# A change to a kernel

A Trainium2 kernel in raw Bass. Each change is traced through the code before it is run; then its result is given, and at the end why.

## The inputs

From the reference program:

~~~python
kernel_name = 'mk_sandwich_d1_jaxref_r8_1c7572'
~~~

The reference program's inputs, by name, type and shape:

~~~text
L0_attn_hidden_states: float32 [2, 1024, 128]
L0_attn_W_basis: float32 [64, 128]
L0_attn_W_v: float32 [128, 128]
L0_attn_b_v: float32 [128]
L0_attn_W_o: float32 [128, 128]
L0_attn_b_o: float32 [128]
L0_ffn_gate_w: float32 [64, 128]
L0_ffn_gate_bias: float32 [64]
L0_ffn_Wg: float32 [64, 88, 128]
L0_ffn_Wu: float32 [64, 88, 128]
L0_ffn_Wd: float32 [64, 128, 88]
L0_ffn_Sg: float32 [176, 128]
L0_ffn_Su: float32 [176, 128]
L0_ffn_Sd: float32 [128, 176]
~~~

## The kernel

This version passes the check below. Parts that the changes do not touch are left out, as marked.

~~~python
from contextlib import ExitStack
import numpy as np
import concourse.bass as bass
from concourse import mybir
F32 = mybir.dt.float32
F32R = mybir.dt.float32r
BF16 = mybir.dt.bfloat16
I32 = mybir.dt.int32
U32 = mybir.dt.uint32
ACT = mybir.ActivationFunctionType
ALU = mybir.AluOpType
AX = mybir.AxisListType
P = 128
EXPERTS = 64
GROUPS = 8
TOP_GROUPS = 4
ROUTED_SCALE = 2.5
EPS = 1e-5
MASKED = -1e30
TAKEN = -3e38
NO_SCORE = 3e38
PACK = 8
PER_CHUNK = P // PACK
def build(nc, x, w_basis_t, w_v, b_v, w_o_t, b_o, gate_w_t, gate_bias, w_experts, w_shared_up,
          w_shared_down, out):
    batches, seq, C = x.shape
    R = w_basis_t.shape[1]
    TILES = batches * seq // P
    QUADS = TILES // 4
    QPB = seq // 512
    TPB = seq // P
    ROUNDS, SETS = w_experts.shape[0], w_experts.shape[1]
    SHARED, _, TWO_S = w_shared_up.shape
    SROWS = TWO_S // 2
    REST = SHARED * SROWS - P
    GATE_AT = 64
    assert SHARED == 2 and SROWS <= P and 0 < REST <= GATE_AT
    SCALE = 1.0 / float(R) ** 0.5
    E = EXPERTS
    GE = E // GROUPS
    assert C == P and QPB == 2 and SETS * PER_CHUNK == E and QUADS == 4
    SPARSE = (0, 1)
    DENSE = (2, 3)
    ST = 4 * len(SPARSE)
    CHOSEN = TOP_GROUPS * GE // 4
    HID = ROUNDS * PACK
# ... lines 47 to 50 left out
    BURST_AFTER = 4
# ... lines 52 to 58 left out
    with ExitStack() as ctx:
# ... lines 60 to 62 left out
        def sb(name, shape, dt=F32):
            return ctx.enter_context(nc.sbuf_tensor(name, shape, dt))
        def sem(name):
            return ctx.enter_context(nc.semaphore(name))
# ... lines 67 to 94 left out
        weights = sb("weights", [P, ST, E])
        place = sb("place", [P, ST, E])
        chosen = sb("chosen", [P, ST, CHOSEN])
        slots = sb("slots", [P, ST, CHOSEN], U32)
        pair_w = sb("pair_w", [P, ST, CHOSEN])
        found = sb("found", [P, CHOSEN, E])
# ... lines 101 to 149 left out
        sel_f = sb_early("sel_f", [P, SETS, PER_CHUNK, PACK])
# ... lines 151 to 158 left out
        marks = sb_early("marks", [P, ST, E], BF16)
        before = sb_early("before", [P, P], BF16)
        ones = sb_early("ones", [P, P], BF16)
        tile_before = sb_early("tile_before", [E, E], BF16)
        through = sb_early("through", [E, E], BF16)
        factor = sb_early("factor", [E, 2], BF16)
        tile_no = sb_early("tile_no", [E, P])
        tile_start = sb_early("tile_start", [E, ST])
        over = sb_early("over", [E, ST])
# ... lines 168 to 174 stand in the diff
        pair_g = sb("pair_g", [P, 2, UNIT_TILES, HID])
        pair_h = sb("pair_h", [P, 2, UNIT_TILES, HID])
        pair_ht = sb("pair_ht", [HID, 2, 2 * P])
        pair_out = sb("pair_out", [P, 4, UNIT_TILES, C])
        picked = sb("picked", [P, 3, CHOSEN, C])
        total = sb("total", [P, 2, C])
# ... lines 181 to 188 left out
        s_pool = sem("pool_step")
# ... lines 190 to 269 left out
        s_unit = sem("unit_table_psum")
        s_tab = sem("unit_table_ready")
        s_ysh = sem("shared_y_kept")
# ... lines 273 to 279 stand in the diff
        s_pgu = sem("pair_gate_up_psum")
        s_pg = sem("pair_gated")
        s_ph = sem("pair_hidden_ready")
        s_php = sem("pair_hidden_t_psum")
        s_pht = sem("pair_hidden_t_ready")
        s_pdn = sem("pair_down_psum")
        s_po = sem("pair_out_ready")
# ... lines 287 to 292 stand in the diff
        def stage(name):
            if name[0] in "ACNT" and len(name) == 3:
                return name[0], int(name[1]), int(name[2])
            return name[0], int(name[1:]), 0
        def stages(names):
            return [stage(name) for name in names.split()]
        PE_ORDER = stages(
# ... lines 300 to 325 stand in the diff
        TURNS = [(q, 2 * r + h) for q, r in ROWS for h in range(1 + (4 * (q % QPB) + r) // 4)]
        def turns_through(row):
            return sum(4 * q + n // 2 <= row for q, n in TURNS)
# ... lines 329 to 334 left out
        def rows_before(q, r):
            mine = rows_bank(q, r)
            own = range(mine, mine + 1 + q % QPB)
            found = [k for k, (p, n) in enumerate(ROWS[:4 * q + r])
                     if rows_bank(p, n) in own or rows_bank(p, n) + p % QPB in own]
            return found[-1] + 1 if found else 0
        def keys_of(q):
            return 4 * (q % QPB) + 4
        def stage_before(at, kinds):
            found = [st for st in PE_ORDER[:at] if st[0] in kinds]
            return found[-1] if found else None
# ... lines 346 to 349 left out
        def turn_of(q, n):
            tiles = min(4, 4 * (q % QPB) + n // 2 + 1 - 4 * (n % 2))
            first = 4 * (n % 2)
            return (ps[:, turn_bank(q, n), 0:P * tiles],
                    exp_t[:, n // 2 % 2, first:first + tiles, :].rearrange("p j n -> p (j n)"))
# ... lines 355 to 375 left out
        PER_ROUND = len(DENSE) * SETS
        ALL_STEPS = STEPS0 + ROUNDS * PER_ROUND
# ... lines 378 to 380 left out
        WD = 2 * P
        def gate_bank(k):
            return 4 if k % 2 == 0 else 2
        LAST_S = ALL_STEPS - PER_ROUND
# ... lines 385 to 387 left out
        UNITS = [(q, 0, 4) for q in DENSE[:-1]] + [(DENSE[-1], lo, 2) for lo in (0, 2)]
# ... lines 389 to 391 left out
            return (1, 0, 7)[u]
        PE_TAIL = stages(
            "Z0 D0 Z1 D1 Z2 D2 Z3 D3 Z4 D4 Z5 D5 Z6 D6 Z7 D7 Z8 T0 D8 Z9 D9 Z10 D10 Z11 D11 T1 "
# ... lines 395 to 401 stand in the diff
        )
        POOL_TAIL = stages("Y0 ")
        def acc_bank(q):
# ... lines 405 to 407 left out
        def step_of(r, k):
            return r * PER_ROUND + STEPS0 + k
# ... lines 410 to 427 left out
        ROUND_STEPS = [(r, k) for r in range(1, ROUNDS - 1) for k in range(PER_ROUND)]
        COMBINE_AT = {(BURST_AFTER + 1) * PER_ROUND + 7 + 5 * t: t for t in range(ST - 1)}
        FINISH_AT = {at + 1: t for at, t in COMBINE_AT.items()}
        block = ctx.enter_context(nc.Block())
        @block.sync
        def _(sp):
            for n in range(2):
                sp.dma_start(x_sb[:, n, :], x_tiles[:, n, :]).then_inc(s_x0[n], 16)
            for half in range(2):
                sp.dma_start(wb_sb[:, R * half:R * half + R], w_basis_t).then_inc(s_wb, 16)
            def load_quad(q):
                sp.dma_start(x_sb[:, 4 * q:4 * q + 4, :],
                             x_tiles[:, 4 * q:4 * q + 4, :]).then_inc(s_x[q], 16)
            load_quad(1)
            sp.dma_start(gw_sb[:], gate_w_t).then_inc(s_gwl, 16)
            sp.dma_start(gb_sb[:], gate_bias.to_broadcast([P, E])).then_inc(s_gwl, 16)
            load_quad(2)
            load_quad(3)
            own = P - SROWS
            ups = [w_shared_up[c].rearrange("h (g n) -> h g n", g=2) for c in range(SHARED)]
            full = sh_raw[:, 0, 0:WD].rearrange("p (g n) -> p g n", g=2)
            sp.dma_start(full[:, :, 0:SROWS], ups[0]).then_inc(s_shl, 16)
            sp.dma_start(full[:, :, SROWS:P], ups[1][:, :, 0:own]).then_inc(s_shl, 16)
            sp.dma_start(sh_raw[0:SROWS, 0, WD:WD + P], w_shared_down[0]).then_inc(s_shl, 16)
            sp.dma_start(sh_raw[SROWS:P, 0, WD:WD + P],
                         w_shared_down[1, 0:own]).then_inc(s_shl, 16)
            sp.dma_start(sh_raw[:, 1, 0:REST], ups[1][:, 1, own:SROWS]).then_inc(s_shl, 16)
            sp.dma_start(sh_raw[:, 1, GATE_AT:GATE_AT + REST],
                         ups[1][:, 0, own:SROWS]).then_inc(s_shl, 16)
            sp.dma_start(sh_raw[0:REST, 1, WD:WD + P],
                         w_shared_down[1, own:SROWS]).then_inc(s_shl, 16)
            for c in range(SETS):
                sp.dma_start(w_raw[:, c, :], w_experts[0, c]).then_inc(s_wl[c], 16)
            sp.wait_ge(s_zero, 1)
            for n in range(PAIR_TILES // 8):
                sp.dma_start(pair_x[8 * P * n:8 * P * n + 8 * P].rearrange("(p a) c -> p (a c)", a=8),
# ... lines 464 to 480 stand in the diff
                sp.dma_start(pair_in[:, g % 4],
                             pair_x[4 * P * g:4 * P * g + 4 * P].rearrange("(t p) c -> p t c", p=P)
                             ).then_inc(s_pin[g % 4], 16)
            def reload(r, c):
                n = (r - 1) * SETS + c
                sp.wait_ge(s_whi, n + 1)
                wait_w_lo(sp, n)
                sp.wait_ge(s_down, last_user(n) + 1)
                sp.dma_start(w_raw[:, c, :], w_experts[r, c]).then_inc(s_wl[c], 16)
            for r in range(1, BURST_AFTER + 2):
                for c in range(SETS):
                    if (r, c) == (BURST_AFTER + 1, SETS - 1):
                        load_late(len(late))
                        for t in range(ST):
                            sp.wait_ge(s_scat[t], 16 * CHOSEN)
# ... lines 496 to 498 left out
                    if (r, c) == (1, 0):
                        sp.wait_ge(s_fill, 16 * (PAIR_TILES // 8))
                        sp.wait_ge(s_rw, SETS * len(DENSE))
                        sp.wait_ge(s_tab, 1)
                        sp.wait_ge(s_ysh, 2)
                        sp.wait_ge(s_down, last_user(0) + 1)
                        sp.wait_ge(s_slots, ST)
                    load_late(3)
            load_pairs(4)
            for u in range(BURST):
# ... lines 509 to 511 left out
                sp.wait_ge(s_po, u + 1)
                sp.dma_start(pair_y[2 * P * u:2 * P * u + 2 * P].rearrange("(t p) c -> p t c", p=P),
                             pair_out[:, u % 4]).then_inc(s_ps[u % 4], 16)
            for r in range(BURST_AFTER + 2, ROUNDS):
                for c in range(SETS):
                    reload(r, c)
            for t in range(ST):
                sp.wait_ge(s_fy, t + 1)
                sp.dma_start(out_tiles[:, t, :], x_sb[:, t, :]).then_inc(s_out, 16)
            for u, (q, first, n) in enumerate(UNITS):
                for t in range(4 * q + first, 4 * q + first + n, n if u + 1 < len(UNITS) else 1):
                    tiles = slice(t, t + (n if u + 1 < len(UNITS) else 1))
                    sp.wait_ge(s_y, u + 1 + t - (4 * q + first))
                    sp.dma_start(out_tiles[:, tiles, :], x_sb[:, tiles, :]).then_inc(s_out, 16)
            sp.wait_ge(s_out, 16 * (ST + len(UNITS) + UNITS[-1][2] - 1))
        @block.gpsimd
        def _(pool):
            g = nc.gpsimd
            steps = [0]
            def link(ins):
                steps[0] += 1
                ins.then_inc(s_pool, 1)
                pool.wait_ge(s_pool, steps[0])
# ... lines 535 to 540 left out
            link(g.memset(vals[:, :, C:C + 4], (EPS * C) ** 0.5))
            g.affine_select(out=ident[:], in_=ident[:], compare_op=ALU.not_equal, fill=1.0, base=0,
                            pattern=[[-1, P]], channel_multiplier=1)
            link(g.affine_select(out=mask_f[:], in_=mask_f[:], compare_op=ALU.is_ge,
                            fill=MASKED, base=0, pattern=[[-1, P]], channel_multiplier=1))
# ... lines 546 to 548 left out
            def make_select():
                link(g.memset(sel_f[:], 0.0))
                for base in (0, -E):
                    link(g.affine_select(out=sel_f[:], in_=sel_f[:], compare_op=ALU.not_equal,
                                         fill=ROUTED_SCALE, base=base, channel_multiplier=1,
                                         pattern=[[-PER_CHUNK, SETS], [-1, PER_CHUNK], [0, PACK]]))
                g.tensor_copy(sel[:], sel_f[:].rearrange("p c e k -> p c (e k)")
                              ).then_inc(s_const, 1)
            def make_rank_constants():
                g.memset(zero[:], 0.0).then_inc(s_zero, 1)
                g.memset(ones[:], 1.0)
                g.memset(factor[:, 0:1], float(PACK))
                g.memset(before[:], 1.0)
# ... lines 562 to 567 stand in the diff
                                fill=0.0, base=0, pattern=[[1, E]], channel_multiplier=-1)
                g.affine_select(out=through[:], in_=through[:], compare_op=ALU.is_ge, fill=0.0,
                                base=0, pattern=[[1, E]], channel_multiplier=-1)
                g.affine_select(out=factor[:], in_=factor[:], compare_op=ALU.is_gt, fill=0.0,
                                base=E - 1, pattern=[[0, 2]], channel_multiplier=-1)
                g.iota(tile_start[:], pattern=[[P, ST]], base=0, channel_multiplier=0,
                       allow_small_or_imprecise_dtypes=True)
                g.iota(tile_no[:], pattern=[[1, P]], base=0, channel_multiplier=0,
                       allow_small_or_imprecise_dtypes=True).then_inc(s_tri, 1)
            def scatter(n):
                t, half = n // 4, n % 4
# ... lines 579 to 581 left out
                if half == 0:
                    pool.wait_ge(s_slots, t + 1)
                for k in (2 * half, 2 * half + 1):
                    g.indirect_dma_start(
                        pair_x, bass.IndirectOffsetOnAxis(ap=slots[:, t, k:k + 1], axis=0),
                        x2_rows[:, t, :], None).then_inc(s_scat[t], 16)
            def gather(t):
                if t >= 3:
                    pool.wait_ge(s_red, t - 2)
                for k in range(CHOSEN):
                    g.indirect_dma_start(
                        picked[:, t % 3, k, :], None, pair_y,
                        bass.IndirectOffsetOnAxis(ap=slots[:, t, k:k + 1], axis=0)
                        ).then_inc(s_pick[t % 3], 16)
            def inv_sqrt_sparse(t):
                pool.wait_ge(s_fvar, t + 1)
                own = slice(t % 2, t % 2 + 1)
                link(g.tensor_scalar(f_var[:, own], f_mv[:, t % 2, 1:2], EPS, None, ALU.add))
                g.tensor_tensor(f_rstd[:, own], f_var[:, own], minus_half[:, 0:1],
# ... lines 601 to 607 left out
            def inv_sqrt(n, k, shifted=False):
# ... lines 609 to 618 left out
                else:
                    link(power)
                    link(g.tensor_scalar(var_e[:], mv[:, k, :, 0], -1.0, None, ALU.mult))
                    g.tensor_tensor(shift[:, k], var_e[:], rstd[:, k],
                                    ALU.mult).then_inc(s_rstd, 1)
# ... lines 624 to 634 left out
            def norm_x(q):
# ... lines 636 to 639 left out
                for t in range(4):
                    ins = g.tensor_scalar(xn[:, q % 2, t, :], x_sb[:, 4 * q + t, :],
                                          mv[:, q % 2, t, 0:1], rstd[:, q % 2, t:t + 1],
                                          ALU.subtract, ALU.mult)
                ins.then_inc(s_xn[q], 1)
            def write_route(q):
                pool.wait_ge(s_winv, q + 1)
                if q in SPARSE:
                    g.tensor_tensor(weights[:, 4 * q:4 * q + 4, :], left[:, :, 0:E],
                                    winv[:, :].unsqueeze(2).to_broadcast([P, 4, E]),
                                    ALU.mult).then_inc(s_route, 1)
# ... lines 651 to 653 left out
                g.tensor_tensor(route[:], left[:, :, 0:E].unsqueeze(2).to_broadcast([P, 4, 2, E]),
                                winv[:, :].unsqueeze(2).unsqueeze(3).to_broadcast([P, 4, 2, E]),
                                ALU.mult).then_inc(s_route, 1)
            def add_bias(q):
# ... lines 658 to 662 left out
                g.tensor_tensor(choice[:, q % 2], scores[:, q % 2],
                                gb_sb[:, :].unsqueeze(1).to_broadcast([P, 4, E]),
                                ALU.add).then_inc(s_choice, 1)
            def mask_groups(q):
# ... lines 667 to 669 left out
                g.tensor_tensor(masked[:].rearrange("p t (g k) -> p t g k", k=GE),
                                choice[:, q % 2].rearrange("p t (g k) -> p t g k", k=GE),
                                group_in[:, :, :].unsqueeze(3).to_broadcast([P, 4, GROUPS, GE]),
                                ALU.mult).then_inc(s_masked, 1)
# ... lines 674 to 712 left out
        def _(act):
# ... lines 714 to 720 left out
            def keep_latent(q):
                own = slice(512 * q, 512 * q + 512)
                act.wait_ge(s_lat, q + 1)
                a.copy(lat_hi[:, own], ps[:, 1, :]).then_inc(s_lhi, 1)
                act.wait_ge(s_lhi, q + 1)
                a.activation(lat_hl[0:R, own], lat_hi[0:R, own], ACT.Identity,
                             scale=SCALE).then_inc(s_lhs, 1)
            def scale(n, k, src, dst):
                act.wait_ge(s_rstd, n + 1)
                for t in range(4):
                    ins = a.activation(dst(t), src(t), ACT.Identity, bias=shift[:, k, t:t + 1],
                                       scale=rstd[:, k, t:t + 1])
# ... lines 733 to 738 left out
            def keep_att(q, h):
# ... lines 740 to 743 left out
                for t in range(2):
                    a.activation(squares[:, t, 0:C + 1], bank[:, t, 0:C + 1], ACT.Square,
                                 scale=float(C) ** -0.5,
                                 accum_out=att_var[:, q % 2, 2 * h + t:2 * h + t + 1])
                a.copy(att[:, q % 2, 2 * h:2 * h + 2, :], bank[:, :, 0:C]).then_inc(s_att, 1)
            def exp_rows_of(q, r):
# ... lines 750 to 754 left out
                rows = ps[:, rows_bank(q, r):rows_bank(q, r) + 1 + q % QPB, :]
# ... lines 756 to 758 left out
            def keep_turn(q, n):
                act.wait_ge(s_etp, TURNS.index((q, n)) + 1)
                src, dst = turn_of(q, n)
                if 4 * q + n // 2 >= 2:
                    act.wait_ge(s_pv, 4 * q + n // 2 - 1)
                a.copy(dst, src).then_inc(s_eta, 1)
# ... lines 765 to 772 left out
            def keep_logits(q):
# ... lines 774 to 776 left out
                a.activation(scores[:, q % 2].rearrange("p t e -> p (t e)"), ps[:, 1, 0:4 * E],
                             ACT.Tanh, scale=0.5).then_inc(s_sc, 1)
# ... lines 779 to 790 left out
            def split_hi(n):
# ... lines 792 to 795 left out
                a.copy(w_hi[:, c, :], w_raw[:, c, 0:WD]).then_inc(s_whi, 1)
# ... lines 797 to 815 left out
            def pair_gate(u):
# ... lines 817 to 820 left out
                a.activation(pair_g[:, u % 2], bank[:, :, 0:HID], ACT.Silu).then_inc(s_pg, 1)
# ... lines 822 to 834 left out
            a.dma_start(bo_sb[:], b_o.to_broadcast([P, C])).then_inc(s_bol, 16)
# ... lines 836 to 839 left out
            for what, q, n in ACT_ORDER:
# ... lines 841 to 844 left out
                elif what == "K":
# ... lines 846 to 863 left out
                elif what == "L":
# ... lines 865 to 867 left out
                    n = WD if q == 0 else GATE_AT + REST
                    a.copy(sh_hi[:, q, 0:n], sh_raw[:, q, 0:n]).then_inc(s_shhi, 1)
                elif what == "R":
                    split_hi(q)
                elif what == "Z":
                    gate(q, q)
# ... lines 874 to 879 stand in the diff
                       ps[:, 6, :]).then_inc(s_ysht, 1)
            def burst():
                keep_pair_x(0)
# ... lines 883 to 890 left out
            for r, k in ROUND_STEPS:
                gate(k, step_of(r, k))
                if (r, k) in ((1, 0), (1, 4)):
                    turned_shared(k // 4)
                if k % 2 == 1:
# ... lines 896 to 906 stand in the diff
                elif what == "Y":
                    act.wait_ge(s_yp, k + 1)
                    for t in range(UNITS[k][2]):
                        ins = a.activation(squares[:, t, 0:C], ps[:, unit_bank(k), P * t:P * t + P],
                                           ACT.Square, scale=float(C) ** -0.5,
                                           accum_out=y_var[:, k % 2, t:t + 1])
                    ins.then_inc(s_yvar, 1)
# ... lines 914 to 920 left out
        def _(dve):
            v = nc.vector
            steps = [0]
            def link(ins):
                steps[0] += 1
                ins.then_inc(s_dve, 1)
                dve.wait_ge(s_dve, steps[0])
            def statistics(k, src, loaded=None, n=4):
# ... lines 929 to 931 left out
                for t in range(n):
                    if loaded:
                        dve.wait_ge(loaded[t], 16)
                    ins = v.bn_stats(stats[:, t, :], src(t))
                link(ins)
                for t in range(n):
                    ins = v.bn_aggr(mv[:, k, t, :], stats[:, t, :])
                ins.then_inc(s_var, 1)
# ... lines 940 to 942 left out
            def latent_lo(q):
                own = slice(512 * q, 512 * q + 512)
                dve.wait_ge(s_lhi, q + 1)
                link(v.tensor_tensor(lat_lo[:, own], ps[:, 1, :], lat_hi[:, own], ALU.subtract))
                v.tensor_scalar(lat_hl[R:2 * R, own], lat_lo[R:2 * R, own], SCALE, None,
                                ALU.mult).then_inc(s_llo, 1)
            def row_max(q, r):
                k = 4 * q + r
                width = P * (4 * (q % QPB) + r + 1)
                rows = ps[:, rows_bank(q, r):rows_bank(q, r) + 1 + q % QPB, :]
                dve.wait_ge(s_rows, k + 1)
                v.tensor_reduce(neg_max[:, k:k + 1],
                                rows.rearrange("p a b -> p (a b)")[:, 0:width],
                                AX.X, ALU.max, negate=True).then_inc(s_max, 1)
            def norm_x0():
# ... lines 958 to 960 left out
                for t in range(4):
                    ins = v.tensor_scalar(xn[:, 0, t, :], x_sb[:, t, :], mv[:, 0, t, 0:1],
                                          rstd[:, 0, t:t + 1], ALU.subtract, ALU.mult)
                    ins.then_inc(s_xn0, 1)
            def add_attention(q):
                k = 2 + q % 2
                dve.wait_ge(s_rstd, NORMS.index(("D", q)) + 1)
                for t in range(4):
                    ins = v.scalar_tensor_tensor(
# ... lines 970 to 972 left out
                ins.then_inc(s_x1, 1)
            tt = v.tensor_tensor
            def route_lo(q):
                dve.wait_ge(s_rthi, dense_at(q) + 1)
                low = route_t[E:P, :]
                tt(low, ps[E:P, 1, :], low, ALU.subtract).then_inc(s_rt, 1)
            def sigmoid_of_tanh(q):
                dve.wait_ge(s_sc, q + 1)
                own = scores[:, q % 2]
                v.tensor_scalar(own, own, 0.5, 0.5, ALU.mult, ALU.add).then_inc(s_sig, 1)
# ... lines 983 to 996 left out
            def choose_groups(q):
                if q:
                    dve.wait_ge(s_masked, q)
                for t in range(4):
                    ins = v.max(group_find[:, t, :], group_score[:, t, :])
                link(ins)
                link(v.memset(group_find[:, :, TOP_GROUPS:8], NO_SCORE))
                for t in range(4):
                    ins = v.match_replace(group_left[:, t, :], group_find[:, t, :],
                                          group_score[:, t, :], TAKEN)
                link(ins)
                tt(group_in[:], group_left[:], group_score[:], ALU.not_equal).then_inc(s_gin, 1)
            def choose_experts(q):
                dve.wait_ge(s_masked, q + 1)
                for t in range(4):
                    ins = v.max(top8[:, t, :], masked[:, t, :])
                link(ins)
                for t in range(4):
                    ins = v.match_replace(left[:, t, 0:E], top8[:, t, :], masked[:, t, :], TAKEN)
                link(ins)
            def pick_scores(q):
                if q:
                    dve.wait_ge(s_route, q)
                v.scalar_tensor_tensor(out=left[:, :, 0:E], in0=left[:, :, 0:E], scalar=TAKEN,
                                       in1=scores[:, q % 2], op0=ALU.is_equal, op1=ALU.mult).then_inc(s_picked, 1)
# ... lines 1022 to 1025 left out
            def center_rows(n):
                dve.wait_ge((s_wvl, s_bol)[n], (16 * 3, 16)[n])
                rows = (wo_sb, bo_sb)[n]
# ... lines 1029 to 1032 left out
            def keep_values(q):
                dve.wait_ge(s_vp, q + 1)
                dve.wait_ge(s_bias, 1)
                v.tensor_tensor(vals[:, 4 * q:4 * q + 4, 0:C],
                                ps[:, 7, :].rearrange("p (t c) -> p t c", t=4),
                                bo_sb[:, :].unsqueeze(1).to_broadcast([P, 4, C]),
                                ALU.add).then_inc(s_v, 1)
            def weigh(k, s, q, group, lo=0, w=512):
# ... lines 1041 to 1043 left out
                v.tensor_tensor(up_w[:, k % 2, 0:w], ps[:, gate_bank(k) + 1, 0:w],
                                route_w[:, group, 512 * dense_at(q) + lo:512 * dense_at(q) + lo + w],
                                ALU.mult).then_inc(s_upw, 1)
            def hidden(k, s, w=512):
# ... lines 1048 to 1051 left out
                v.tensor_tensor(hid[:, s % DEEP, 0:w], ps[:, gate_bank(k), 0:w], up_w[:, k % 2, 0:w],
                                ALU.mult).then_inc(s_hid, 1)
            def mark(q):
                v.tensor_scalar(marks[:, 4 * q:4 * q + 4, :], left[:, :, 0:E], TAKEN, None,
                                ALU.is_equal).then_inc(s_mark, 1)
            def count_tiles():
                dve.wait_ge(s_cnt, 1)
                dve.wait_ge(s_tri, 1)
                link(v.tensor_scalar(over[:], tile_start[:], ps[0:E, 6, 0:1], None, ALU.is_lt))
                link(v.tensor_reduce(over[:, 0:1], over[:], AX.X, ALU.add))
                v.tensor_copy(tiles_of[:], over[:, 0:1]).then_inc(s_tiles, 1)
            def give_slots():
                dve.wait_ge(s_rank, 1)
                link(v.scalar_tensor_tensor(out=place[:].rearrange("p t e -> p (t e)"),
                                            in0=ps[:, 6, :], scalar=1.0,
                                            in1=marks[:].rearrange("p t e -> p (t e)"),
                                            op0=ALU.add, op1=ALU.mult))
                for t in range(ST):
                    ins = v.max(chosen[:, t, :], place[:, t, :])
                link(ins)
                v.tensor_scalar(slots[:], chosen[:], -1.0, None, ALU.add).then_inc(s_slots, ST)
# ... lines 1073 to 1076 left out
            def keep_units():
                dve.wait_ge(s_unit, 1)
                gate, down = [ps[0:1, 6, P * i:P * i + PAIR_TILES].rearrange("p (u t) -> p u t", t=UNIT_TILES)
                              for i in (1, 2)]
                v.tensor_copy(unit_at[:, 0:BURST, 0, :], gate)
# ... lines 1082 to 1097 stand in the diff
                dve.wait_ge(s_up, ups_through(last_user(n - SETS)))
                tt(w_lo[:, c, :], w_raw[:, c, 0:WD], w_hi[:, c, :],
                   ALU.subtract).then_inc(s_wlo, 1)
            def pair_hidden(u):
# ... lines 1102 to 1105 left out
                tt(pair_h[:, u % 2], bank[:, :, HID:2 * HID], pair_g[:, u % 2],
                   ALU.mult).then_inc(s_ph, 1)
            def keep_pair_h(u):
# ... lines 1109 to 1111 left out
                v.tensor_copy(pair_ht[:, u % 2, :],
                              ps[0:HID, 5, 0:2 * P]).then_inc(s_pht, 1)
            def burst():
                pair_hidden(0)
                for i in range(BURST):
# ... lines 1117 to 1134 stand in the diff
                v.bn_aggr(f_mv[:, own, :], f_stats[:, own, :]).then_inc(s_fvar, 1)
            def finish(t):
                own = t % 2
                dve.wait_ge(s_frstd, t + 1)
                link(v.tensor_scalar(total[:, own, :], total[:, own, :], f_mv[:, own, 0:1],
                                     f_rstd[:, own:own + 1], ALU.subtract, ALU.mult))
                tt(x_sb[:, t, :], total[:, own, :], x1_sb[:, t, :], ALU.add).then_inc(s_fy, 1)
            for what, q, n in DVE_ORDER:
# ... lines 1143 to 1155 left out
                elif what == "K":
                    dve.wait_ge(s_wvop, 2)
                    dve.wait_ge(s_boc, 1)
                    tt(bo_sb[:], bo_sb[:], ps[:, 6, 0:C], ALU.add).then_inc(s_bias, 1)
# ... lines 1160 to 1163 left out
                elif what == "X":
# ... lines 1165 to 1191 left out
                elif what == "Z":
                    rows = REST if is_rest(q) else P
# ... lines 1194 to 1198 left out
                    tt(hid[0:rows, q % DEEP, :], gated[0:rows, q % 2, :], ps[0:rows, bank, :],
                       ALU.mult).then_inc(s_hid, 1)
# ... lines 1201 to 1206 left out
            for r, k in ROUND_STEPS:
                s = step_of(r, k)
                weigh(k, s, quad_of(k), k // 2)
# ... lines 1210 to 1217 stand in the diff
                if at in COMBINE_AT:
                    combine(COMBINE_AT[at])
                if at in FINISH_AT:
                    finish(FINISH_AT[at])
            for what, k, _ in DVE_TAIL:
# ... lines 1223 to 1226 left out
                elif what == "R":
                    split_lo((ROUNDS - 1) * SETS + k)
                elif what == "K":
# ... lines 1230 to 1232 left out
                elif what == "C":
                    dve.wait_ge(s_wl[SETS - 1], 16 * ROUNDS)
                    rows = w_raw[:, SETS - 1, WD:WD + P]
                    link(v.bn_stats(wc_stats[:], rows))
                    link(v.bn_aggr(wc_mean[:], wc_stats[:]))
                    v.tensor_scalar(wc[:], rows, wc_mean[:, 0:1], None,
                                    ALU.subtract).then_inc(s_wc, 1)
                elif what == "O":
# ... lines 1241 to 1243 left out
                    tt(rest, ps[:, 6, 0:256], rest, ALU.add).then_inc(s_yt, 1)
# ... lines 1245 to 1250 left out
                elif what == "N":
                    q, first, n = UNITS[k]
# ... lines 1253 to 1258 left out
                    for t in range(n):
                        tile = 4 * q + first + t
                        ins = v.scalar_tensor_tensor(
# ... lines 1262 to 1264 left out
                        if t + 1 == n or k + 1 == len(UNITS):
                            ins.then_inc(s_y, 1)
        @block.tensor
        def _(pe):
# ... lines 1269 to 1273 left out
            def bank0_free(at):
                found = [st for st in PE_ORDER[:at]
# ... lines 1276 to 1332 left out
            def score_rows(q, r, at):
                base = (q // QPB) * seq
# ... lines 1335 to 1342 left out
                first = rows_bank(q, r)
                own = lat_hl[:, 512 * q + P * r:512 * q + P * r + P]
# ... lines 1345 to 1353 left out
            def turn_exp(q, n, at):
# ... lines 1355 to 1363 left out
                first = 4 * (n % 2)
# ... lines 1365 to 1442 left out
            def last_down(s):
                pe.wait_ge(s_wc, 1)
                pe.wait_ge(s_hid, s + 1)
                for t in range(2):
                    own = slice(P * t, P * t + P)
# ... lines 1448 to 1504 left out
            def tile_ends():
                pe.wait_ge(s_slots, ST)
# ... lines 1507 to 1528 left out
            for at, (what, q, n) in enumerate(PE_ORDER):
# ... lines 1530 to 1561 left out
                elif what == "X":
# ... lines 1563 to 1570 left out
                    mm = t_.transpose(ps[:, 4, P * t:P * t + P],
                                      pair_in[:, g % 4, 2 * (u % 2) + t, :], ident[:])
                mm.then_inc(s_pxp, 1)
            def unit_offsets(i):
# ... lines 1575 to 1581 stand in the diff
                if u >= 2:
# ... lines 1583 to 1593 stand in the diff
                pe.wait_ge(s_ph, u + 1)
                if u >= 1:
                    pe.wait_ge(s_pht, u)
                for t in range(UNIT_TILES):
                    mm = t_.transpose(ps[0:HID, 5, P * t:P * t + P],
                                      pair_h[:, u % 2, t, :], ident[:])
                mm.then_inc(s_php, 1)
            def pair_down(u, at):
# ... lines 1602 to 1606 left out
                rows = down_w[:, :, :].rearrange("k e h -> k (e h)")
                for t in range(UNIT_TILES):
                    mm = t_.matmul(ps[:, pair_bank(u), P * t:P * t + P],
                                   pair_ht[:, u % 2, P * t:P * t + P], rows[:, bass.ds(at[t], C)],
                                   start=True, stop=True)
                mm.then_inc(s_pdn, 1)
            def dense_down(s):
                if s < FIRST_STEPS:
                    first_down(s)
                else:
                    k = (s - STEPS0) % PER_ROUND
                    down(s, quad_of(k), w_raw[:, k // 2, :], P)
            def burst(lagged):
                pe.wait_ge(s_hid, lagged[0] + 1)
                turn_pairs(0)
# ... lines 1622 to 1628 stand in the diff
                    gate_at, down_at = unit_offsets(i + 1)
                    if i + 2 < BURST:
                        turn_pairs(i + 2)
                    if i + 1 < BURST:
# ... lines 1633 to 1639 left out
            for r, k in ROUND_STEPS:
# ... lines 1641 to 1650 left out
                if (r, k) == (BURST_AFTER, PER_ROUND - 1):
                    burst([s - LAG + 1 + n for n in range(LAG)])
            for what, k, _ in PE_TAIL:
                if what == "Z":
                    q, c, lo, w = LAST[k]
                    if q == DENSE[0]:
                        wait_w_lo(pe, (ROUNDS - 1) * SETS + c)
# ... lines 1658 to 1670 left out
                elif what == "T":
# ... lines 1672 to 1674 left out
                    q, first, n = UNITS[k]
# ... lines 1676 to 1682 left out
def kernel(L0_attn_hidden_states, L0_attn_W_basis, L0_attn_W_v, L0_attn_b_v, L0_attn_W_o,
# ... lines 1684 to 1687 left out
    E, I, H = L0_ffn_Wg.shape
# ... lines 1689 to 1716 left out
~~~

## The check

Each version is built for the chip and then run in the instruction-level simulator with its race detector on. The run must end, and the outputs must be finite and agree with the reference within bounds. A version can fail by a data race, a semaphore race, a deadlock, NaN or inf, wrong values, a read of memory that it has not written, or a refusal by the build. The simulator fills memory that was never written with NaN and refuses most reads of bytes that still belong to an earlier tile.

## Change 1, to the kernel above

~~~diff
--- before.py
+++ after.py
@@ -168,7 +168,7 @@
         tiles_of = sb_early("tiles_of", [E, 1], BF16)
         passed = sb_early("passed", [E, P], BF16)
         early.close()
-        gu_w = sb("gu_w", [P, ROUNDS, 2, E * PACK])
+        gu_w = sb("gu_w", [P, ROUNDS, SETS * 2 * P + P])
         down_w = sb("down_w", [HID, E, C])
         pair_in = sb("pair_in", [P, 4, 4, C])
         pair_xt = sb("pair_xt", [P, 2, 2 * P])
@@ -273,7 +273,7 @@
         s_yshp = sem("shared_y_turned_psum")
         s_ysht = sem("shared_y_turned")
         s_scat = [sem(f"pairs_scattered{t}") for t in range(ST)]
-        s_late = sem("late_weights_loaded")
+        s_late = [sem(f"late_weights_loaded{b}") for b in range(3)]
         s_pin = [sem(f"pair_tiles_loaded{b}") for b in range(4)]
         s_pxp = sem("pair_xt_psum")
         s_px = sem("pair_xt_ready")
@@ -287,6 +287,8 @@
         s_ps = [sem(f"pair_out_stored{b}") for b in range(4)]
         s_pick = [sem(f"pairs_gathered{b}") for b in range(3)]
         s_red = sem("pairs_summed")
+        s_wgt = sem("pairs_weighed")
+        s_pw = sem("pair_weights_ready")
         s_fvar = sem("sparse_variance_ready")
         s_frstd = sem("sparse_rstd_ready")
         s_fy = sem("sparse_y_ready")
@@ -300,26 +302,26 @@
             "P0 Q0 K0 A00 V0 P1 A01 A02 T00 Q1 A03 T02 C00 C01 T04 T06 A10 C02 C03 A11 P2 T10 "
             "V1 A12 A13 T11 Q2 T12 T13 C10 C11 P3 T14 A20 V2 Q3 T15 T16 A21 T17 C12 C13 T20 "
             "A22 A23 E0 V3 F0 T22 A30 C20 T24 A31 T26 C21 T30 A32 T31 C22 C23 T32 T33 C30 A33 "
-            "E1 T34 F1 T35 C31 T36 Z0 T37 C32 C33 Z1 D0 E2 F2 D1 Z2 X0 Z3 X1 D2 X2 D3 X3 E3 F3 "
-            "Z4 Z5 G2 D4 N20 D5 N21 Z6 Z7 D6 Z8 D7 Z9 D8 Z10 D9 Z11 D10 G3 D11 N30 N31 Z12 Z13 "
+            "E1 T34 F1 T35 C31 T36 Z0 T37 C32 C33 Z1 D0 E2 F2 D1 Z2 X0 E3 F3 Z3 D2 X1 Z4 D3 X2 "
+            "Z5 G2 D4 X3 N20 D5 N21 Z6 Z7 D6 Z8 D7 Z9 D8 Z10 D9 Z11 D10 G3 D11 N30 N31 Z12 Z13 "
             "Z14 D12 Z15 D13 "
         )
         ACT_ORDER = stages(
             "P0 Q0 K0 A00 P1 A01 T00 Q1 T02 A02 A03 C01 T04 T06 A10 R0 C03 A11 T10 P2 T11 A12 "
             "T12 T13 Q2 C11 P3 A13 T14 T15 Q3 T16 T17 Y0 A20 A21 C13 R1 E0 T20 A22 R2 F0 A23 "
             "L0 L1 T22 T24 A30 T26 C21 A31 T30 C23 T31 Y1 T32 T33 A32 E1 T34 F1 T35 A33 C31 Z0 "
-            "T36 T37 Y2 C33 Z1 E2 F2 O0 Z2 Z3 R3 Y3 O1 E3 F3 G2 Z4 Z5 N20 N21 Z6 Z7 Z8 Z9 Z10 "
+            "T36 T37 Y2 C33 Z1 E2 F2 Y3 O0 Z2 E3 F3 Z3 R3 Z4 O1 Z5 G2 N20 N21 Z6 Z7 Z8 Z9 Z10 "
             "Z11 G3 N30 N31 Z12 R4 Z13 Z14 R5 Z15 "
         )
         DVE_ORDER = stages(
             "S0 P0 S1 B0 B1 Q0 K0 A00 V0 A01 A02 S2 A03 Q1 A10 S3 A11 A12 V1 A13 U0 Q2 A20 X0 "
             "V2 A21 Q3 A22 A23 U1 V3 X1 A30 F0 A31 H0 A32 J0 I0 L0 O0 U2 M0 A33 X2 F1 H1 J1 Z0 "
-            "I1 L1 O1 Z1 U3 M1 Y0 F2 H2 Y1 J2 X3 Z2 Y2 I2 Z3 Y3 O2 M2 F3 G2 H3 Z4 Z5 J3 Z6 Z7 "
+            "I1 L1 O1 Z1 U3 X3 M1 F2 H2 Y0 Z2 J2 Y1 Z3 I2 O2 M2 Y2 F3 G2 H3 Z4 Y3 Z5 J3 Z6 Z7 "
             "I3 O3 M3 Z8 Z9 Z10 G3 Z11 Z12 R4 Z13 Z14 R5 Z15 "
         )
         POOL_ORDER = stages(
             "B0 S1 P1 S2 P2 S3 D0 K0 P3 X0 R0 D1 R1 R2 F0 X1 L0 L1 E0 J0 D2 M0 F1 X2 J1 E1 D3 "
-            "F2 M1 E2 J2 X3 R3 I0 E3 I1 M2 F3 I2 I3 J3 I4 I5 I6 M3 "
+            "X3 F2 M1 E2 J2 R3 E3 I0 I1 M2 F3 I2 I3 J3 I4 I5 I6 M3 "
             + " ".join(f"I{n}" for n in range(7, 32))
         )
         ROWS = [(q, r) for q in range(QUADS) for r in range(4)]
@@ -395,7 +397,7 @@
             "D12 T2 D13 "
         )
         ACT_TAIL = stages(
-            "Z0 Z1 R2 Z2 Z3 R3 Z4 Z5 Z6 Z7 O0 Z8 Z9 O1 Z10 Z11 P0 Y1 Y2 "
+            "Z0 Z1 R2 K7 Z2 Z3 R3 Z4 Z5 Z6 Z7 O0 Z8 Z9 O1 Z10 Z11 P0 Y1 Y2 "
         )
         DVE_TAIL = stages(
             "Z0 Z1 R2 Z2 K7 Z3 R3 V7 Z4 C0 Z5 Z6 Z7 Z8 S0 Z9 N0 Z10 Z11 O2 N1 N2 "
@@ -464,17 +466,24 @@
                              zero[:]).then_inc(s_fill, 16)
             def late_weights():
                 for r in range(ROUNDS):
-                    for half in range(2):
-                        yield (gu_w[:, r, half, :].rearrange("p (c n) -> p c n", c=SETS),
-                               w_experts[r, :, :, P * half:P * half + P].rearrange("c h n -> h c n"))
-                for r in range(ROUNDS):
-                    yield (down_w[PACK * r:PACK * r + PACK].rearrange("k (c j) h -> k c j h", c=SETS),
-                           w_experts[r, :, :, WD:WD + P].rearrange("c (j k) h -> k c j h", k=PACK))
+                    for c in range(0, SETS, 2):
+                        yield (gu_w[:, r, WD * c:WD * c + 2 * WD].rearrange("p (c n) -> p c n", c=2),
+                               w_experts[r, c:c + 2, :, 0:WD].rearrange("c h n -> h c n"))
+                for k in range(PACK):
+                    for c in range(0, SETS, 2):
+                        e = PER_CHUNK * c
+                        rows = w_experts[:, c:c + 2, :, WD:WD + P].rearrange(
+                            "r c (j k) h -> r k (c j) h", k=PACK)
+                        yield (down_w[k:HID:PACK, e:e + 2 * PER_CHUNK, :], rows[:, k])
             late = list(late_weights())
+            LATE = len(late)
             def load_late(n):
                 for _ in range(min(n, len(late))):
+                    done = LATE - len(late)
+                    if done >= 3:
+                        sp.wait_ge(s_late[done % 3], 16 * (done // 3))
                     to, src = late.pop(0)
-                    sp.dma_start(to, src).then_inc(s_late, 16)
+                    sp.dma_start(to, src).then_inc(s_late[done % 3], 16)
             def load_pairs(g):
                 if g >= 4:
                     sp.wait_ge(s_pxp, 2 * (g - 4) + 2)
@@ -562,6 +571,11 @@
                 g.memset(tile_before[:], float(P))
                 g.memset(through[:], 1.0)
                 link(g.memset(factor[:, 1:2], float(C)))
+                for c in range(1, SETS):
+                    link(g.affine_select(out=factor[:, 0:1], in_=factor[:, 0:1],
+                                         compare_op=ALU.not_equal, fill=float(PACK + P),
+                                         base=1 - PER_CHUNK * c, pattern=[[0, 1]],
+                                         channel_multiplier=1))
                 g.affine_select(out=before[:], in_=before[:], compare_op=ALU.is_gt, fill=0.0, base=0,
                                 pattern=[[1, P]], channel_multiplier=-1)
                 g.affine_select(out=tile_before[:], in_=tile_before[:], compare_op=ALU.is_gt,
@@ -874,6 +888,15 @@
                 elif what == "O":
                     act.wait_ge(s_down, SHARED * q + SHARED)
                     a.copy(y_t[:, q, :], ps[:, acc_bank(q), :]).then_inc(s_ysh, 1)
+            def weigh_pairs(t):
+                b = t % 3
+                if t == 0:
+                    act.wait_ge(s_pw, 1)
+                act.wait_ge(s_pick[b], 16 * CHOSEN * (t // 3 + 1))
+                for k in range(CHOSEN):
+                    ins = a.activation(picked[:, b, k, :], picked[:, b, k, :], ACT.Copy,
+                                       scale=pair_w[:, t, k:k + 1])
+                ins.then_inc(s_wgt, 1)
             def turned_shared(q):
                 act.wait_ge(s_yshp, q + 1)
                 a.copy(shared_y[:, 4 * q:4 * q + 4, :].rearrange("p t c -> p (t c)"),
@@ -896,11 +919,16 @@
                     split_hi(r * SETS + k // 2 + AHEAD)
                 if (r, k) == (BURST_AFTER, PER_ROUND - 1):
                     burst()
+                at = r * PER_ROUND + k
+                if at in COMBINE_AT:
+                    weigh_pairs(COMBINE_AT[at])
             for what, k, _ in ACT_TAIL:
                 if what == "Z":
                     gate(k, LAST_S + k, w=LAST[k][3])
                 elif what == "R":
                     split_hi((ROUNDS - 1) * SETS + k)
+                elif what == "K":
+                    weigh_pairs(k)
                 elif what == "P":
                     act.wait_ge(s_eps, 1)
                     a.activation(deviation[:, 0, 2:3], eps_col[:], ACT.Sqrt)
@@ -1082,16 +1110,21 @@
                 v.tensor_copy(unit_at[:, BURST:, 0, :], gate[:, 0:2, :])
                 v.tensor_copy(unit_at[:, 0:2, 1, :], down[:, 0:2, :])
                 v.tensor_copy(unit_at[:, 2:, 1, :], down).then_inc(s_tab, 1)
-            def pair_weights(t):
-                if t == 0:
+            def pair_weights(i):
+                t = i // 3
+                if i == 0:
                     dve.wait_ge(s_route, len(SPARSE))
-                link(tt(found[:], place[:, t, :].unsqueeze(1).to_broadcast([P, CHOSEN, E]),
-                        chosen[:, t, :].unsqueeze(2).to_broadcast([P, CHOSEN, E]), ALU.is_equal))
-                link(tt(found[:], found[:],
-                        weights[:, t, :].unsqueeze(1).to_broadcast([P, CHOSEN, E]), ALU.mult))
-                link(v.tensor_reduce(pair_w[:, t, :], found[:], AX.X, ALU.add))
-                if t + 1 == ST:
-                    link(v.tensor_scalar(pair_w[:], pair_w[:], ROUTED_SCALE, None, ALU.mult))
+                if i % 3 == 0:
+                    link(tt(found[:], place[:, t, :].unsqueeze(1).to_broadcast([P, CHOSEN, E]),
+                            chosen[:, t, :].unsqueeze(2).to_broadcast([P, CHOSEN, E]), ALU.is_equal))
+                elif i % 3 == 1:
+                    link(tt(found[:], found[:],
+                            weights[:, t, :].unsqueeze(1).to_broadcast([P, CHOSEN, E]), ALU.mult))
+                else:
+                    link(v.tensor_reduce(pair_w[:, t, :], found[:], AX.X, ALU.add))
+                if i + 1 == 3 * ST:
+                    v.tensor_scalar(pair_w[:], pair_w[:], ROUTED_SCALE, None,
+                                    ALU.mult).then_inc(s_pw, 1)
             def split_lo(n):
                 c = n % SETS
                 dve.wait_ge(s_whi, n + 1)
@@ -1117,18 +1150,18 @@
                     keep_pair_h(i)
                     if i + 1 < BURST:
                         pair_hidden(i + 1)
+                    if i % 2 == 1 and 3 <= i < 3 + 6 * ST:
+                        pair_weights(i // 2 - 1)
             def combine(t):
                 b, own = t % 3, t % 2
-                dve.wait_ge(s_pick[b], 16 * CHOSEN * (t // 3 + 1))
+                dve.wait_ge(s_wgt, t + 1)
                 if t == 0:
                     dve.wait_ge(s_ysht, len(SPARSE))
                 if t >= 2:
                     dve.wait_ge(s_fy, t - 1)
-                link(tt(picked[:, b], picked[:, b],
-                        pair_w[:, t, :].unsqueeze(2).to_broadcast([P, CHOSEN, C]), ALU.mult))
-                ins = v.tensor_reduce(total[:, own, :], picked[:, b].rearrange("p k c -> p c k"),
-                                      AX.X, ALU.add)
-                ins.then_inc(s_red, 1)
+                link(tt(picked[:, b, 0:4], picked[:, b, 0:4], picked[:, b, 4:8], ALU.add))
+                link(tt(picked[:, b, 0:2], picked[:, b, 0:2], picked[:, b, 2:4], ALU.add))
+                tt(total[:, own, :], picked[:, b, 0], picked[:, b, 1], ALU.add).then_inc(s_red, 1)
                 dve.wait_ge(s_red, t + 1)
                 link(tt(total[:, own, :], total[:, own, :], shared_y[:, t, :], ALU.add))
                 link(v.bn_stats(f_stats[:, own, :], total[:, own, :]))
@@ -1210,8 +1243,6 @@
                 hidden(k, s)
                 if k % 2 == 1:
                     split_lo(r * SETS + k // 2 + AHEAD)
-                if r == 1:
-                    pair_weights(k)
                 if (r, k) == (BURST_AFTER, PER_ROUND - 1):
                     burst()
                 at = r * PER_ROUND + k
@@ -1575,7 +1606,7 @@
                 _, at = nc.values_load_multi_w_load_instructions(
                     unit_at[0:1, i].rearrange("p a t -> p (a t)"), engines=[mybir.EngineType.PE],
                     min_val=0, max_val=C * (E - 1),
-                    skip_runtime_bounds_check_because="counts of 63 rows of 0 or 1, times 8 or 128")
+                    skip_runtime_bounds_check_because="63 rows of 0 or 1, times 8, 128 or 136")
                 return at[0:UNIT_TILES], at[UNIT_TILES:]
             def pair_gate_up(u, at):
                 pe.wait_ge(s_px, u + 1)
@@ -1583,11 +1614,12 @@
                     pe.wait_ge(s_ph, u - 1)
                 for t in range(UNIT_TILES):
                     first = nc.s_assert_within(
-                        at[t], min_val=0, max_val=PACK * (E - 1),
-                        skip_runtime_bounds_check_because="a count of 63 rows of 0 or 1, times 8")
+                        at[t], min_val=0, max_val=WD * (SETS - 1) + PACK * (PER_CHUNK - 1),
+                        skip_runtime_bounds_check_because="63 rows of 0 or 1, times 8 or 136")
+                    own = gu_w[:, :, bass.ds(first, WD)].rearrange("p r (h n) -> p h r n", h=2)
                     mm = t_.matmul(ps[:, 2 + u % 2, 256 * t:256 * t + 2 * HID],
                                    pair_xt[:, u % 2, P * t:P * t + P],
-                                   gu_w[:, :, :, bass.ds(first, PACK)].rearrange("p r h n -> p h r n"),
+                                   own[:, :, :, 0:PACK],
                                    start=True, stop=True)
                 mm.then_inc(s_pgu, 1)
             def turn_pair_hidden(u):
@@ -1622,7 +1654,8 @@
                 turn_pairs(1)
                 for s in lagged:
                     dense_down(s)
-                pe.wait_ge(s_late, 16 * 3 * ROUNDS)
+                for b in range(3):
+                    pe.wait_ge(s_late[b], 16 * len(range(b, 2 * ROUNDS + 2 * PACK, 3)))
                 pe.wait_ge(s_tab, 1)
                 pair_gate_up(0, unit_offsets(0)[0])
                 for i in range(BURST + 1):
~~~

### Trace

1. The hunks in order.
 - `gu_w` becomes [P, ROUNDS, SETS*2*P + P].
 - `s_late` becomes three semaphores; `s_wgt` and `s_pw` are new.
 - The PE, ACT, DVE and POOL orders move the X/Y ranking stages and the quad-3 stages; ACT_TAIL gains K7.
 - `late_weights` and `load_late` get new slices and waits.
 - `factor` column 0 gets three extra `affine_select`s.
 - New ACT `weigh_pairs` scales `picked` in place.
 - `pair_weights` is split into 24 steps and moved from round 1 into the DVE burst.
 - `combine` becomes an add tree.
 - PE `pair_gate_up` reads a 256-wide window; the PE wait on `s_late` is split in three.

2. Sizes. E=64, GE=8, CHOSEN=4*8/4=8, ST=8, PER_CHUNK=16, so SETS=4; PER_ROUND=8; WD=256. A `gu_w` row is 4*256+128=1152 floats against 1024 before. ROUNDS is `w_experts.shape[0]`, 88/8 = 11 rounds (HID=88), so the growth is 11*128*4 = 5.5 KiB per partition. Many allocations are omitted, so the total cannot be formed. This stays an open, unproved risk.

3. Does every byte that PE reads in `gu_w` get written? The DMA writes `WD * c : WD * c + 2 * WD` for c=0 and 2, so 0..511 and 512..1023. For expert 16c+j the gate columns are at 256c+8j and the up columns 128 later. The largest `first` is 256*3+8*15=888. The window ends at 1144, inside 1152. `own[:, :, :, 0:PACK]` keeps 888..895 and 1016..1023. The 128 pad columns are in bounds for the slice but never read. Closed.

4. Does `factor` give that offset? The fill is where 1-16c+p = 0, so p=15, 31, 47, with value 136; the others hold 8, and row 63 is zeroed by the later select. With rows below e counted, the sum is 8e+128*(e//16). For e=16 it is 15*8+136=256; for e=47, 45*8+... is 47*8+2*128=632, and 256*2+8*15=632; for e=63, 504+384=888. 136=17*8 is exact in bf16. The match is full.

5. Pool ordering on `factor`. The column-0 memset is not linked itself, but the linked memset after it is. The Trainium skill says that each Q7 core takes an instruction after finishing its own share of the earlier one, and completion needs all cores; so the wait covers both memsets. Each new select is linked before the next one and before the final select on `factor[:]`. Every operand is in SBUF. Closed.

6. `down_w`. The destination `down_w[k:HID:PACK, e:e + 32, :]` is partitions k, k+8, ..., 11 of them, matching row 8r+k. The source merges (c j): the stride of c is 128 rows and of j 8 rows, and 16*8=128, so the merge is regular for a dense tensor. k=0..7 and c=0,2 cover all 88 partitions and experts 0..63. Only dim 0 steps partitions; the Trainium skill warns about later dims stepping partitions in a DMA, and here none does. It does not say that a step of 8 in dim 0 is refused.

7. `s_late` counts. LATE = 11*2+8*2 = 38. Trip done=3 waits slot 0 for 16, done=4 slot 1 for 16, done=37 slot 1 for 16*12=192. Thus each slot has one DMA in flight. At the end the slots hold 208, 208 and 192; PE waits 16*len(range(b,38,3)), the same values. `load_late(3)` runs per reload, with a final `load_late(len(late))`, so all are issued. No wait can be met by a mixture of two transfers.

8. Does growing `gu_w` overwrite early buffers still in use? It is allocated after `early.close()`. At (1,0) SP waits on `s_fill`, `s_rw`, `s_tab`, `s_ysh`, `s_down` and `s_slots` before the first late load, and the ranking users of `factor`, `marks` and `passed` are behind `s_tab` and `s_slots`. Later tensors shift up with it. No break is visible.

9. `pair_weights` in the burst. Calls come at odd i from 3 to 49, index i//2-1 = 0..23 = 3*ST. BURST is not printed; 8192 pairs over 64 experts need up to 127 tiles of 128, so 64 units of two tiles, above 49. Steps 0, 1 and 2 for each t are linked, so `found` is not overwritten before the reduce ends. Index 23 does the reduce, links it, then scales `pair_w` and increments `s_pw`. The inputs `place`, `chosen`, `weights` are not early buffers and are not rewritten in the lines printed.

10. `weigh_pairs`. At t=0 ACT waits `s_pw` 1, then `s_pick[b]` for 128*(t//3+1): 128 for t=0, 256 for t=3, 384 for t=7, the full count of eight gathers. Each activation is Copy with a [P,1] fp32 SBUF scale and no pointer bias; the Trainium skill allows a per-partition scale and lists copy as present in every table set. ACT is FIFO, and the increment rides on the eighth instruction. Closed.

11. `combine`. DVE waits `s_wgt` t+1. The adds are 8 to 4, 4 to 2 and 2 to `total`; the first two are linked, the last increments `s_red` and is waited for. In-place operands coincide exactly with in0, and 0:4 and 4:8 are disjoint. `gather(t)` reuses a slot after `s_red` t-2, so after the last read of that slot. `total` reuse still waits `s_fy`.

12. Could ACT and DVE block each other? COMBINE_AT is 47+5t; ACT at t=3 (step 62) needs gather 3, which needs combine 0 at DVE step 47, which needs ACT only up to 47. In the tail ACT K7 precedes Z2 and needs gather 7, hence combine 4; DVE K7 follows Z2, whose ACT gate follows K7. No cycle.

13. The moved stages. PE: Z2 X0 E3 F3 Z3 D2 X1 Z4 D3 X2 Z5 G2 D4 X3. DVE: U3 X3 M1 F2 H2 Y0 Z2 J2 Y1 Z3 I2 O2 M2 Y2 F3 G2 H3 Z4 Y3 Z5. Y0 takes X0; D2 needs DVE Z2, after Y0; X1 precedes D3, which needs Z3 after Y1; X2 precedes G2, and Y2 precedes F3; D4 needs Z4, before Y3, and X3 follows D4. ACT O0 needs D1, O1 needs D3, both earlier on PE than what ACT gives next. On POOL, D3 precedes X3 as DVE X3 requires, and J2 precedes M2. No loop of waits appears in the printed names.

14. Is bank 6 safe? `count_tiles`, `give_slots` and `keep_units` all read bank 6. Before, DVE Y3 came before G2; now it comes after G2 and Z4, so following G2 no longer implies following Y3. Whether N20 writes bank 6 is in omitted lines. E3 now falls between D1 and D2, while E2 already sat between D0 and D1, so E does not share the open accumulator bank of those steps. `stage_before` takes its predecessor from PE_ORDER itself, which suits reordering. The rest is unknown.

15. Weighing. Offsets, counts, coverage and the new ACT-to-DVE handoff all close. The riskiest new access is PE's window read at `first`=888, closed by the load of columns 512..1023 and the three `s_late` waits. What remains is unseen: the space for 5.5 KiB more and the bank guards around the moved X/N stages, the second as a possible race. The forecast is a pass.

Verdict before the run: it passes the check (chance of passing: 73 in 100).

### Result

The version passed the check. It also gave the right result on a Trainium2 chip.

## Why change 1 passed

A near version failed with a data race:

~~~text
RaceCondition: Single-core race (core 0)
READ(factor) without proper synchronization with prior op WRITE(factor) which is Pool instruction #39, but this READ is only synchronized with Pool instructions through #35.
Prior Instruction I-611 :  PL Memset out=[dt.bfloat16@factor_set:[[2, 64], [1, 1]]] mode=Const constant=16640 
Current Instruction I-616 :  PL TensorScalarAffineSelect out=[dt.bfloat16@factor_set:[[2, 64], [1, 1]]] in=[R[Pool_val_1124597760_617], dt.bfloat16@factor_set:[[2, 64], [1, 1]]] base=-15 pattern=[[0, 1]] channel_multiplier=1 compare_op=AluOpType.not_equal fill_value=nan  update:S[pool_step]++1
~~~

From that version to this one:

~~~diff
--- before.py
+++ after.py
@@ -304,5 +304,5 @@
             "A22 A23 E0 V3 F0 T22 A30 C20 T24 A31 T26 C21 T30 A32 T31 C22 C23 T32 T33 C30 A33 "
             "E1 T34 F1 T35 C31 T36 Z0 T37 C32 C33 Z1 D0 E2 F2 D1 Z2 X0 E3 F3 Z3 D2 X1 Z4 D3 X2 "
-            "Z5 G2 D4 N20 X3 D5 N21 Z6 Z7 D6 Z8 D7 Z9 D8 Z10 D9 Z11 D10 G3 D11 N30 N31 Z12 Z13 "
+            "Z5 G2 D4 X3 N20 D5 N21 Z6 Z7 D6 Z8 D7 Z9 D8 Z10 D9 Z11 D10 G3 D11 N30 N31 Z12 Z13 "
             "Z14 D12 Z15 D13 "
         )
@@ -571,5 +571,5 @@
                 g.memset(tile_before[:], float(P))
                 g.memset(through[:], 1.0)
-                g.memset(factor[:, 1:2], float(C))
+                link(g.memset(factor[:, 1:2], float(C)))
                 for c in range(1, SETS):
                     link(g.affine_select(out=factor[:, 0:1], in_=factor[:, 0:1],
~~~

The easiest place to break was the new loop on `factor`. Each `g.affine_select(out=factor[:, 0:1], in_=factor[:, 0:1], ...)` reads a column that `g.memset(factor[:, 0:1], float(PACK))` wrote a few Pool instructions earlier with no wait of its own. The line that keeps it right is `link(g.memset(factor[:, 1:2], float(C)))`: `link` increments `s_pool` and makes Pool wait for the new count, so the earlier column-0 memset is covered too. Change 1 keeps that line and places its loop after it.

The near version had the bare `g.memset(factor[:, 1:2], float(C))`. It also had `N20` before `X3` in `PE_ORDER`, but the message names only Pool instructions on `factor`, so that swap is not what removes this race. Its message names the pair. I-611 is the memset with constant 16640, which is 0x4100, bf16 8.0, so it is the `PACK` column and not the 128.0 of `C`. I-616 has base -15, which is `1 - PER_CHUNK * c` at c=1. The write is Pool instruction #39, and the read was synchronized only through #35.

The deciding rule is the message's: a Pool read needs a wait or an explicit drain covering the earlier Pool write. The Trainium skill states the chip hazard for partitions that a different core wrote. Both operands here cover the same 64 partitions, so harm from the near version on a chip is not shown (not run).

The trace in hindsight. The forecast was right. Step 5 decided it: it saw that the column-0 memset "is not linked itself" and closed it by the linked memset that follows, whose `link` the near version lacked.



Step 15 ranked the window read at 888 as riskiest; that count is right (256*3+8*15, ending at 1144 of 1152), but the near run points to `factor`.

Step 9 estimated an unprinted `BURST`, and steps 13 and 14 rested on omitted stage bodies. The result settles the open doubts for this version: the space for the larger `gu_w` suffices, and no race or deadlock was reported for the moved stages.

To carry over. When a change adds a Pool instruction that reads what an earlier Pool memset wrote, find the completion wait between the two, even when it is attached to a later memset of another column.
